# Graph attention layer with feed-forward network and two-expert routing

A Trainium2 kernel in raw Bass, and a series of changes to it. Each change is traced through the code, then its result is given.

The kernel runs as a sequence of blocks in which each engine has its own program and semaphores order the data between them. The first block projects 25 blocks of 128 nodes, and later blocks load the sorted edges into 416 slots of 128 and compute the attention terms. The aggregation block walks the slots in 13 steps of four lots of eight: GPSIMD gathers source rows into `xg`, the vector engine weights them and builds one-hots in `hot5`, the tensor engine sums each slot into one of eight PSUM banks, and the vector engine adds each bank into `acc` or `acc_odd`. Semaphores such as `s_gbfree`, `s_lot`, `s_sum` and `s_sumfree` hand lots and bank halves from one engine to the next. Most large buffers are views of one arena whose columns are reused from block to block, and further blocks apply the feed-forward network and the routed experts.

## The inputs

The reference program's inputs, by name, type and shape:

~~~text
x: float32 [3125, 256]
src: int32 [50000]
dst: int32 [50000]
edge_type_2: int32 [50000]
edge_weight: float32 [50000]
L0_gnn_W_src: float32 [256, 256]
L0_gnn_W_dst: float32 [256, 256]
L0_gnn_att_src: float32 [2, 8, 32]
L0_gnn_att_dst: float32 [2, 8, 32]
L0_gnn_bias: float32 [256]
L0_gnn_ln1_g: float32 [256]
L0_gnn_ln1_b: float32 [256]
L0_gnn_ln2_g: float32 [256]
L0_gnn_ln2_b: float32 [256]
L0_gnn_ffn_W1: float32 [1024, 256]
L0_gnn_ffn_b1: float32 [1024]
L0_gnn_ffn_W2: float32 [256, 1024]
L0_gnn_ffn_b2: float32 [256]
L0_ffn_gate_w: float32 [256, 16]
L0_ffn_gate_b: float32 [16]
L0_ffn_w1: float32 [16, 256, 512]
L0_ffn_b1: float32 [16, 512]
L0_ffn_w2: float32 [16, 512, 256]
L0_ffn_b2: float32 [16, 256]
L0_ffn_gamma: float32 [256]
L0_ffn_beta: float32 [256]
~~~

## The kernel

This version passes the check below. Parts that the changes do not touch are left out, as marked.

~~~python
import concourse.bass as bass
from concourse import mybir
from contextlib import ExitStack
P = 128
N_NODES = 3125
BLOCKS = -(-N_NODES // P)
ROWS = BLOCKS * P
N_EDGES = 50000
EDGE_TILES = -(-N_EDGES // P)
D = 256
KD = D // P
H, C = 8, 32
T = 2
F = 1024
KF = F // P
EXPERTS, FE = 16, 512
KE = FE // P
EPS = 1e-5
LOT = 8
LOTS = 4
STEP = LOTS * LOT
CHUNKS = P // H
PER_CHUNK = -(-(EDGE_TILES + BLOCKS) // CHUNKS)
SLOTS = CHUNKS * PER_CHUNK
STEPS = SLOTS // STEP
SLOT_GROUPS = -(-SLOTS // P)
SCAN = PER_CHUNK * P
NEG = -3.0e38
SUMS = D + 2 * H + 1
ASSIGN = 2 * BLOCKS
TILES = (2 * ROWS + EXPERTS * (P - 1)) // P
GROUP = 5
GT = GROUP * P
# ... lines 34 to 37 left out
ALU = mybir.AluOpType
ACT = mybir.ActivationFunctionType
AX = mybir.AxisListType.X
def take(eng, sem, n=1):
    eng.wait_ge(sem, n)
    eng.sem_inc(sem, -n)
class Chain:
# ... lines 45 to 50 left out
    def also(self, ins):
        ins.then_inc(self.sem, 1)
        self.n += 1
    def close(self):
        self.eng.wait_ge(self.sem, self.n)
        self.eng.sem_inc(self.sem, -self.n)
        self.n = 0
def numbers(nc, eng, row, most):
    _, got = nc.values_load_multi_w_load_instructions(
        row, engines=[eng.engine], min_val=0, max_val=most,
        skip_runtime_bounds_check_because="the numbers are clamped on the chip when they are made")
    return got
def build(nc, a, out, scratch, stages=9):
    ctx = ExitStack()
    with ctx:
        def sem(name):
            return ctx.enter_context(nc.semaphore(name))
        def sb(name, shape, dt=fp32):
            return ctx.enter_context(nc.sbuf_tensor(name, shape, dt))
        banks = [ctx.enter_context(nc.psum_tensor(f"bank{i}", [P, 512], fp32)) for i in range(8)]
# ... lines 71 to 77 left out
        def at(off, *dims, dt=fp32):
            n = 1
            for d in dims:
                n *= d
            assert off + n <= 44000, (off, n)
            v = arena[:, off:off + n]
            if dt != fp32:
                v = v.bitcast(dt)
            if len(dims) == 2:
                v = v.rearrange("p (a b) -> p a b", b=dims[1])
            elif len(dims) == 3:
                v = v.rearrange("p (a b c) -> p a b c", b=dims[1], c=dims[2])
            return v
# ... lines 91 to 97 left out
        PW = D + 4 * H
# ... lines 99 to 125 left out
        s_projd = sem("projections_copied")
        def turn_slot(j):
            return banks[j % 3][:, 0:D].rearrange("p (k n) -> p k n", k=KD)
        s_tab = sem("tables_ready")
# ... lines 130 to 138 left out
        with nc.Block() as block:
            @block.sync
            def _(sp):
                sp.dma_start(xb, a["x"].rearrange("(t p) d -> p t d", p=P)).then_inc(s_x, 16)
                sp.dma_start(wv[:, :, 0:D], a["W_srcT"].rearrange("(k p) n -> p k n", p=P)).then_inc(s_w, 16)
                sp.dma_start(wsrc, a["W_src"].rearrange("(k p) n -> p k n", p=P)).then_inc(s_w, 16)
                sp.dma_start(wdst, a["W_dst"].rearrange("(k p) n -> p k n", p=P)).then_inc(s_w, 16)
                sp.dma_start(att, a["att"].rearrange("(k p) n -> p k n", p=P)).then_inc(s_w, 16)
                sp.wait_ge(s_tab, 1)
                sp.dma_start(scratch["xs"].rearrange("(t p) d -> p t d", p=P), xs).then_inc(s_store, 16)
                sp.dma_start(scratch["xln"].rearrange("(t p) d -> p t d", p=P), xb).then_inc(s_store, 16)
                sp.dma_start(scratch["s"].rearrange("(t p) d -> p t d", p=P), sd[:, :, 0:2 * H]).then_inc(s_store, 16)
                sp.wait_ge(s_store, 48)
            @block.gpsimd
            def _(g):
                link = Chain(g, pool_step)
                link.also(g.memset(ident[:, :], 0.0))
                link.also(g.memset(ones[:, :], 1.0))
                link.also(g.memset(before[:, :], 1.0))
                link.also(g.memset(heads[:, :, :], 1.0))
                link(g.iota(lane[:, :], pattern=[[1, P]], base=0, channel_multiplier=0,
                            allow_small_or_imprecise_dtypes=True))
                link.also(g.iota(part[:, :], pattern=[[1, 1]], base=0, channel_multiplier=1,
                                 allow_small_or_imprecise_dtypes=True))
                link.also(g.affine_select(out=ident[:, :], in_=ident[:, :], compare_op=ALU.not_equal, fill=1.0,
                                          base=0, pattern=[[-1, P]], channel_multiplier=1))
                link.also(g.affine_select(out=before[:, :], in_=before[:, :], compare_op=ALU.is_gt, fill=0.0,
                                          base=0, pattern=[[1, P]], channel_multiplier=-1))
                link(g.affine_select(out=heads[:, :, :], in_=heads[:, :, :], compare_op=ALU.is_ge, fill=0.0,
                                     base=0, pattern=[[P, KD], [-C, H]], channel_multiplier=1))
                link(g.affine_select(out=heads[:, :, :], in_=heads[:, :, :], compare_op=ALU.is_ge, fill=0.0,
                                     base=C - 1, pattern=[[-P, KD], [C, H]], channel_multiplier=-1))
                link.close()
                g.sem_inc(s_const, 1)
            @block.vector
            def _(v):
                link = Chain(v, dve_step)
                v.wait_ge(s_const, 1)
                v.wait_ge(s_w, 64)
                for k in range(KD):
                    for t in range(2 * T):
                        link.also(v.tensor_scalar(attm[:, k, t, :], heads[:, k, :], att[:, k, t:t + 1], None, ALU.mult))
                link.close()
                v.sem_inc(s_attm, 1)
                v.wait_ge(s_x, 16)
                for b in range(BLOCKS):
                    link.also(v.bn_stats(stats[:, b, :], xb[:, b, :]))
                v.wait_ge(dve_step, link.n)
                stats_to_scales(v, link, stats, mean, rstd, tmp1, 1).then_inc(s_var, 1)
                v.wait_ge(s_v, 1)
                v.tensor_copy(wv[:, :, D:], banks[7][:, 0:KD * 4 * H].rearrange("p (k n) -> p k n", k=KD)).then_inc(s_vc, 1)
                v.wait_ge(s_std, 1)
                link(v.reciprocal(rstd, rstd))
                link.close()
                v.sem_inc(s_xlfree, GROUP)
                with v.Fori(0, BLOCKS // GROUP) as g:
                    for j in range(GROUP):
                        b = bass.ds(g * GROUP + j, 1)
                        take(v, s_xlfree)
                        v.tensor_scalar(xl[:, j, :], xb[:, b, :], mean[:, b], rstd[:, b],
                                        ALU.subtract, ALU.mult).then_inc(s_xl, 1)
                for b in range(BLOCKS):
                    link.also(v.tensor_scalar(xb[:, b, :], xb[:, b, :], mean[:, b:b + 1], rstd[:, b:b + 1],
                                              ALU.subtract, ALU.mult))
                v.wait_ge(s_projd, 1)
                link.also(v.tensor_copy(dtab[:, :, 0:2 * H], sd[:, :, 2 * H:4 * H]))
                link(v.tensor_tensor(dtab[:, :, 2 * H:], sd[:, :, 0:H], sd[:, :, 2 * H:3 * H], ALU.add))
                link(v.scalar_tensor_tensor(out=dtab[:, :, 2 * H:], in0=dtab[:, :, 2 * H:], scalar=0.2,
                                            in1=dtab[:, :, 2 * H:], op0=ALU.mult, op1=ALU.max))
                link.close()
                v.sem_inc(s_tab, 1)
            @block.scalar
            def _(s):
                s.wait_ge(s_var, 1)
                s.activation(rstd, rstd, ACT.Sqrt).then_inc(s_std, 1)
                def turned_copy(j):
                    take(s, s_tr)
                    s.activation(xt[:, j, :, :], turn_slot(j), ACT.Copy).then_inc(s_xt, 1)
                def projected_copy(g, j):
                    take(s, s_pj)
                    s.activation(proj[:, bass.ds(g * GROUP + j, 1), :], banks[3 + j][:, 0:PW], ACT.Copy).then_inc(s_pjfree, 1)
                with s.Fori(0, BLOCKS // GROUP) as g:
                    turned_copy(0)
                    for j in range(1, GROUP):
                        turned_copy(j)
                        projected_copy(g, j - 1)
                    projected_copy(g, GROUP - 1)
                s.wait_ge(s_pjfree, GROUP)
                s.sem_inc(s_projd, 1)
            @block.tensor
            def _(pe):
                pe.wait_ge(s_attm, 1)
                for m in range(KD):
                    for w, (wt, c0) in enumerate(((wsrc, 0), (wdst, T))):
                        for k in range(KD):
                            last = pe.matmul(banks[7][:, m * 4 * H + w * 2 * H: m * 4 * H + (w + 1) * 2 * H],
                                             wt[:, k, m * P:(m + 1) * P], attm[:, k, c0:c0 + T, :],
                                             start=(k == 0), stop=(k == KD - 1))
                last.then_inc(s_v, 1)
                pe.wait_ge(s_vc, 1)
                pe.sem_inc(s_pjfree, GROUP)
                def turn(j):
                    take(pe, s_xl)
                    for k in range(KD):
                        last = pe.transpose(turn_slot(j)[:, k, :], xl[:, j, k * P:(k + 1) * P], ident[:, :])
                    last.then_inc(s_tr, 1)
                def project(j):
                    take(pe, s_xt)
                    pe.sem_inc(s_xlfree, 1)
                    take(pe, s_pjfree)
                    for k in range(KD):
                        last = pe.matmul(banks[3 + j][:, 0:PW], xt[:, j, k, :], wv[:, k, :], start=(k == 0), stop=(k == KD - 1))
                    last.then_inc(s_pj, 1)
                with pe.Fori(0, BLOCKS // GROUP) as g:
                    turn(0)
                    for j in range(1, GROUP):
                        turn(j)
                        project(j - 1)
                    project(GROUP - 1)
        if stages == 1:
            return
        AHEAD = (LOTS - 1) * LOT
        src_at = sb("src_at", [P, SLOTS + AHEAD], u32)
        srct_at = sb("srct_at", [P, SLOTS + AHEAD], u32)
        local = sb("local", [P, SLOTS + LOT])
        key = sb("key", [P, SLOTS])
        kind = sb("kind", [P, SLOTS])
        weight = sb("weight", [P, SLOTS])
        blk = sb("blk", [P, SLOTS], i32)
        o = 0
        lastrow_i = at(o, EDGE_TILES, dt=i32)[0:1, :]; o += EDGE_TILES
        lastrow = at(o, EDGE_TILES)[0:1, :]; o += EDGE_TILES
        tilerow = at(o, EDGE_TILES)[0:1, :]; o += EDGE_TILES
        junk = at(o, EDGE_TILES); o += EDGE_TILES
        slot_tile = at(o, SLOT_GROUPS); o += SLOT_GROUPS
        slot_tile_i = at(o, SLOT_GROUPS, dt=u32); o += SLOT_GROUPS
        slot_blk = at(o, SLOT_GROUPS); o += SLOT_GROUPS
        slot_off = at(o, SLOT_GROUPS); o += SLOT_GROUPS
        slot_no = at(o, SLOT_GROUPS); o += SLOT_GROUPS
        diag = at(o, SLOT_GROUPS, P); o += SLOT_GROUPS * P
# ... lines 279 to 298 left out
        with nc.Block() as block:
            @block.sync
            def _(sp):
                sp.dma_start(lastrow_i, a["dst"].rearrange("(a t) e -> a t e", a=1)[:, :, P - 1],
                             allow_slow_non_contiguous=True).then_inc(s_last, 16)
            @block.gpsimd
            def _(g):
                g.iota(tilerow, pattern=[[1, EDGE_TILES]], base=0, channel_multiplier=0,
                       allow_small_or_imprecise_dtypes=True).then_inc(s_iota, 1)
                g.wait_ge(s_iota, 1)
                g.iota(slot_no, pattern=[[P, SLOT_GROUPS]], base=0, channel_multiplier=1,
                       allow_small_or_imprecise_dtypes=True).then_inc(s_iota, 1)
                g.wait_ge(s_stile, 1)
                for i, name in enumerate(("src", "dst", "kind", "weight")):
                    for q in range(SLOT_GROUPS):
                        g.indirect_dma_start(out=raw[i][:, q, :], out_offset=None, in_=a[name],
                                             in_offset=bass.IndirectOffsetOnAxis(ap=slot_tile_i[:, q:q + 1], axis=0)
                                             ).then_inc(s_rec, 16)
            @block.vector
            def _(v):
# ... lines 319 to 357 left out
                for i, dst in enumerate((src_at, srct_at, local, key, kind, weight)):
                    v.wait_ge(s_rt, i + 1)
                    v.tensor_copy(dst[:, 0:SLOTS], banks[2 + i % 2][:, 0:SLOTS]).then_inc(s_rtc, 1)
                v.wait_ge(s_rtc, 6)
            @block.tensor
            def _(pe):
                pe.wait_ge(s_lrow, 1)
                pe.matmul(banks[0][:, 0:EDGE_TILES], ones[0:1, :], lastrow, start=True, stop=True).then_inc(s_lbc, 1)
                pe.wait_ge(s_diag, 1)
                pe.matmul(banks[1][:, :], ones[:, :], diag.rearrange("p q n -> p (q n)"), start=True, stop=True).then_inc(s_bbc, 1)
                pe.wait_ge(s_rows, 1)
                for i, rows in enumerate((rsrc, rsrct, rlocal, rkey, rkind, raw[3])):
                    if i >= 2:
                        pe.wait_ge(s_rtc, i - 1)
                    for q in range(SLOT_GROUPS):
                        last = pe.transpose(banks[2 + i % 2][:, q * P:(q + 1) * P], rows[:, q, :], ident[:, :])
                    last.then_inc(s_rt, 1)
        if stages == 2:
            return
        o = 0
        alpha = at(o, SLOTS, H); o += SLOTS * H
        selfe = at(o, SLOTS, H); o += SLOTS * H
        mx = at(o, SLOTS, H); o += SLOTS * H
        edge_end = o
        sg = at(o, STEP, H); o += STEP * H
        idx_a = at(o, STEP, dt=u32); o += STEP
        hot = at(o, 2, LOT * P); o += 2 * LOT * P
        hotT = at(o, 2, LOT * P); o += 2 * LOT * P
        d0 = at(o, LOT, H); o += LOT * H
        d1 = at(o, LOT, H); o += LOT * H
        nkind = at(o, SLOTS); o += SLOTS
        s_ga = [sem(f"source_terms_gathered{h}") for h in range(LOTS)]
        s_gafree = [sem(f"source_terms_used{h}") for h in range(LOTS)]
        s_idx_a = sem("source_term_numbers_ready")
        s_hot = sem("onehots_ready")
        s_hott = sem("onehots_turned")
        s_hotc = sem("turned_onehots_copied")
        s_dsel = sem("destination_terms_selected")
        s_dfree = sem("destination_terms_used")
        def make_hot(v, buf, sl):
            return v.tensor_tensor(buf.rearrange("p (s n) -> p s n", n=P),
                                   lane[:, :].unsqueeze(1).to_broadcast([P, LOT, P]),
                                   local[:, sl].unsqueeze(2).to_broadcast([P, LOT, P]), ALU.is_equal)
        def gather(g, s_idx, s_done, rows, idx, table):
            with g.Fori(0, STEPS) as i:
                for h in range(LOTS):
                    take(g, s_idx)
                    for n in range(h * LOT, (h + 1) * LOT):
                        g.indirect_dma_start(out=rows[:, n, :], out_offset=None, in_=table,
                                             in_offset=bass.IndirectOffsetOnAxis(ap=idx[:, n:n + 1], axis=0)
                                             ).then_inc(s_done[h], 16)
        def copy_numbers(s, s_free, s_idx, idx, numbers_at, i, h):
            n = h % LOTS * LOT
            take(s, s_free[h % LOTS])
            s.activation(idx[:, n:n + LOT], numbers_at[:, bass.ds(i * STEP + h * LOT, LOT)], ACT.Copy).then_inc(s_idx, 1)
        with nc.Block() as block:
            @block.gpsimd
            def _(g):
                gather(g, s_idx_a, s_ga, sg, idx_a, scratch["s"].rearrange("n (t h) -> (n t) h", t=T))
            @block.vector
            def _(v):
                link = Chain(v, dve_step)
                link(v.tensor_scalar(nkind, kind[:, :], -1.0, 1.0, ALU.mult, ALU.add))
                link.close()
                for h in range(LOTS):
                    v.sem_inc(s_gafree[h], 1)
                make_hot(v, hot[:, 0, :], bass.ds(0, LOT)).then_inc(s_hot, 1)
                with v.Fori(0, STEPS) as i:
                    for h in range(LOTS):
                        sl = bass.ds(i * STEP + h * LOT, LOT)
                        make_hot(v, hot[:, (h + 1) % 2, :], bass.ds(i * STEP + (h + 1) * LOT, LOT)).then_inc(s_hot, 1)
                        take(v, s_dsel)
                        dsel = banks[4 + h % 2][:, 0:LOT * 3 * H].rearrange("p (s n) -> p s n", n=3 * H)
                        link.also(v.tensor_copy(selfe[:, sl, :], dsel[:, :, 2 * H:]))
                        link.also(v.tensor_tensor(d0, dsel[:, :, 0:H], nkind[:, sl].unsqueeze(2).to_broadcast([P, LOT, H]), ALU.mult))
                        link(v.tensor_tensor(d1, dsel[:, :, H:2 * H], kind[:, sl].unsqueeze(2).to_broadcast([P, LOT, H]), ALU.mult))
                        v.sem_inc(s_dfree, 1)
                        link(v.tensor_tensor(d0, d0, d1, ALU.add))
                        v.wait_ge(s_ga[h], (i + 1) * (16 * LOT))
                        link(v.tensor_tensor(d0, d0, sg[:, h * LOT:(h + 1) * LOT, :], ALU.add))
                        v.sem_inc(s_gafree[h], 1)
                        link(v.scalar_tensor_tensor(out=alpha[:, sl, :], in0=d0, scalar=0.2, in1=d0, op0=ALU.mult, op1=ALU.max))
                    link.close()
            @block.scalar
            def _(s):
                def turned_copy(h):
                    for q in range(2):
                        take(s, s_hott)
                        s.activation(hotT[:, h % 2, q * 512:(q + 1) * 512], banks[2 * (h % 2) + q][:, :], ACT.Copy).then_inc(s_hotc, 1)
                for h in range(LOTS - 1):
                    copy_numbers(s, s_gafree, s_idx_a, idx_a, srct_at, 0, h)
                turned_copy(0)
                with s.Fori(0, STEPS) as i:
                    for h in range(LOTS):
                        turned_copy(h + 1)
                        copy_numbers(s, s_gafree, s_idx_a, idx_a, srct_at, i, h + LOTS - 1)
            @block.tensor
            def _(pe):
                def turn(h):
                    take(pe, s_hot)
                    for q in range(2):
                        for j in range(4):
                            last = pe.transpose(banks[2 * (h % 2) + q][:, j * P:(j + 1) * P],
                                                hot[:, h % 2, (4 * q + j) * P:(4 * q + j + 1) * P], ident[:, :])
                        last.then_inc(s_hott, 1)
                pe.sem_inc(s_dfree, 2)
                turn(0)
                with pe.Fori(0, STEPS) as i:
                    for h in range(LOTS):
                        blocks = numbers(nc, pe, blk[0:1, bass.ds(i * STEP + h * LOT, LOT)], BLOCKS - 1)
                        take(pe, s_hotc, 2)
                        take(pe, s_dfree)
                        for j in range(LOT):
                            last = pe.matmul(banks[4 + h % 2][:, j * 3 * H:(j + 1) * 3 * H], hotT[:, h % 2, j * P:(j + 1) * P],
                                             dtab[:, bass.ds(blocks[j], 1), :], start=True, stop=True)
                        last.then_inc(s_dsel, 1)
                        turn(h + 1)
# ... lines 475 to 505 left out
        with nc.Block() as block:
            @block.sync
            def _(sp):
                sp.wait_ge(s_ends, 1)
                sp.dma_start(scratch["ends"], ends).then_inc(s_cr, 16)
                sp.wait_ge(s_cr, 16)
                sp.dma_start(endrow, scratch["ends"].rearrange("(c h) v -> h c v", h=H)).then_inc(s_cr, 16)
                sp.wait_ge(s_crback, 1)
                sp.dma_start(scratch["ends2"].rearrange("(c h) v -> h c v", h=H),
                             ebwd.rearrange("h (c v) -> h c v", v=2)).then_inc(s_cr, 16)
                sp.wait_ge(s_cr, 48)
                sp.dma_start(eback, scratch["ends2"]).then_inc(s_cr, 16)
            @block.vector
            def _(v):
# ... lines 520 to 559 left out
                with v.Fori(0, PER_CHUNK // 2) as i:
                    for u in range(2):
                        v.tensor_copy(backcol[:, u, :], turned[:, bass.ds((2 * i + u) * P, P)]).then_inc(s_bk, 1)
                    for u in range(2):
                        take(v, s_bt)
# ... lines 565 to 568 left out
                link.also(v.tensor_tensor(alpha, alpha, mx, ALU.subtract))
                link.also(v.tensor_tensor(selfe, selfe, mx, ALU.subtract))
                link.also(v.memset(sums_in[:, :, 2 * H:], 1.0))
                link.close()
                v.sem_inc(s_dif, 1)
                v.wait_ge(s_exp, 2)
                link(v.tensor_tensor(alpha, sums_in[:, :, 0:H], weight[:, :].unsqueeze(2).to_broadcast([P, SLOTS, H]), ALU.mult))
                link.close()
            @block.scalar
            def _(s):
                with s.Fori(0, PER_CHUNK // 2) as i:
                    for u in range(2):
                        take(s, s_ptr)
                        s.activation(both[:, :, bass.ds((2 * i + u) * P, P)],
                                     banks[u][:, 0:2 * P].rearrange("p (v e) -> p v e", v=2), ACT.Copy).then_inc(s_pcp, 1)
                s.wait_ge(s_dif, 1)
                s.activation(sums_in[:, :, 0:H], alpha, ACT.Exp).then_inc(s_exp, 1)
                s.activation(sums_in[:, :, H:2 * H], selfe, ACT.Exp).then_inc(s_exp, 1)
            @block.tensor
            def _(pe):
                with pe.Fori(0, PER_CHUNK // 2) as i:
                    for u in range(2):
                        take(pe, s_pack)
                        for w in range(2):
                            last = pe.transpose(banks[u][:, w * P:(w + 1) * P], pack[:, u, w, :], ident[:, :])
                        last.then_inc(s_ptr, 1)
                with pe.Fori(0, PER_CHUNK // 2) as i:
                    for u in range(2):
                        take(pe, s_bk)
                        pe.transpose(banks[4 + u][:, 0:P], backcol[:, u, :], ident[:, :]).then_inc(s_bt, 1)
        if stages == 4:
            return
        o = edge_end + SLOTS * (2 * H + 1)
        xg = at(o, STEP, D); o += STEP * D
        idx_b = at(o, STEP, dt=u32); o += STEP
        hot5 = at(o, 2, LOT * P); o += 2 * LOT * P
        acc_at = 30000
        assert o <= acc_at
        acc = at(acc_at, BLOCKS, SUMS)
        acc_odd = at(acc_at + BLOCKS * SUMS, BLOCKS, SUMS)
        s_gb = [sem(f"source_rows_gathered{h}") for h in range(LOTS)]
        s_gbfree = [sem(f"source_rows_used{h}") for h in range(LOTS)]
        s_lot = sem("lot_weighted")
        s_sum = sem("slot_summed")
        s_sumfree = sem("slot_sum_added")
        s_idx_b = sem("source_row_numbers_ready")
        HB = LOT // 2
        with nc.Block() as block:
            @block.gpsimd
            def _(g):
                gather(g, s_idx_b, s_gb, xg, idx_b, scratch["xs"])
            @block.scalar
            def _(s):
                for h in range(LOTS - 1):
                    copy_numbers(s, s_gbfree, s_idx_b, idx_b, src_at, 0, h)
                with s.Fori(0, STEPS) as i:
                    for h in range(LOTS):
                        copy_numbers(s, s_gbfree, s_idx_b, idx_b, src_at, i, h + LOTS - 1)
            @block.vector
            def _(v):
                for h in range(LOTS):
                    v.sem_inc(s_gbfree[h], 1)
                link = Chain(v, dve_step)
                link.also(v.memset(acc, 0.0))
                link.also(v.memset(acc_odd, 0.0))
                link.close()
                def weigh(i, h):
                    sl = bass.ds(i * STEP + h * LOT, LOT)
                    link.also(make_hot(v, hot5[:, h % 2, :], sl))
                    v.wait_ge(s_gb[h], (i + 1) * (16 * LOT))
                    rows = xg[:, h * LOT:(h + 1) * LOT, :].rearrange("p s (h c) -> p (s h) c", c=C)
                    link.also(v.tensor_tensor(rows, rows, alpha[:, sl, :].rearrange("p s h -> p (s h)").unsqueeze(2).to_broadcast([P, LOT * H, C]), ALU.mult))
                def blocks_of(i, h):
                    return numbers(nc, v, blk[0:1, bass.ds(i * STEP + h * LOT, LOT)], BLOCKS - 1)
                def add(h, blocks):
                    for j in range(LOT):
                        into = (acc, acc_odd)[j % 2][:, bass.ds(blocks[j], 1), :]
                        if j >= 2:
                            v.wait_ge(dve_step, link.n - 1)
                        v.wait_ge(s_sum, j + 1)
                        link.also(v.tensor_tensor(into, into, banks[j][:, 0:SUMS], ALU.add))
                        if j % HB == HB - 1:
                            v.wait_ge(dve_step, link.n)
                            v.sem_inc(s_sumfree, 1)
                    v.sem_inc(s_sum, -LOT)
                    v.sem_inc(s_gbfree[h], 1)
                def weighed():
                    link.close()
                    v.sem_inc(s_lot, 1)
                with v.Fori(0, STEPS) as i:
                    weigh(i, 0)
                    weighed()
                    for h in range(1, LOTS):
                        weigh(i, h)
                        blocks = blocks_of(i, h - 1)
                        weighed()
                        add(h - 1, blocks)
                    add(LOTS - 1, blocks_of(i, LOTS - 1))
                    link.close()
                link(v.tensor_tensor(acc, acc, acc_odd, ALU.add))
                link.close()
            @block.tensor
            def _(pe):
                pe.sem_inc(s_sumfree, 2)
                with pe.Fori(0, STEPS) as i:
                    for h in range(LOTS):
                        take(pe, s_lot)
                        for j in range(LOT):
                            if j % HB == 0:
                                take(pe, s_sumfree)
                            onehot = hot5[:, h % 2, j * P:(j + 1) * P]
                            pe.matmul(banks[j][:, 0:D], onehot, xg[:, h * LOT + j, :], start=True, stop=True)
                            last = pe.matmul(banks[j][:, D:SUMS], onehot, sums_in[:, bass.ds(i * STEP + h * LOT + j, 1), :],
                                             start=True, stop=True)
                            last.then_inc(s_sum, 1)
        if stages == 5:
            return
        h1 = at(0, BLOCKS, D)
        xln = at(BLOCKS * D, BLOCKS, D)
        x1 = at(2 * BLOCKS * D, BLOCKS, D)
        x0 = at(3 * BLOCKS * D, BLOCKS, D)
        o = 4 * BLOCKS * D
        stats = at(o, BLOCKS, 6); o += BLOCKS * 6
        mean = at(o, BLOCKS); o += BLOCKS
        rstd = at(o, BLOCKS); o += BLOCKS
        tmp1 = at(o, BLOCKS); o += BLOCKS
        none_in = at(o, BLOCKS); o += BLOCKS
# ... lines 696 to 701 left out
        fmid = at(acc_at + KD * GT, KF, GT)
        o = acc_at + BLOCKS * SUMS
        vecs = at(o, 6, D); o += 6 * D
        fw1 = at(o, KD, F); o += KD * F
# ... lines 706 to 733 left out
        with nc.Block() as block:
            @block.sync
            def _(sp):
                sp.dma_start(h1, scratch["xs"].rearrange("(t p) d -> p t d", p=P)).then_inc(s_nin, 16)
                sp.dma_start(xln, scratch["xln"].rearrange("(t p) d -> p t d", p=P)).then_inc(s_nin, 16)
                sp.dma_start(x0, a["x"].rearrange("(t p) d -> p t d", p=P)).then_inc(s_nin, 16)
                sp.dma_start(fw1, a["ffn_W1T"].rearrange("(k p) n -> p k n", p=P)).then_inc(s_fw, 16)
                sp.dma_start(fw2, a["ffn_W2T"].rearrange("(k p) n -> p k n", p=P)).then_inc(s_fw, 16)
                sp.wait_ge(s_x1, 1)
                sp.dma_start(scratch["x1"].rearrange("(t p) d -> p t d", p=P), x1).then_inc(s_x1st, 16)
                sp.wait_ge(s_xn, 1)
                sp.dma_start(scratch["xn"].rearrange("(t p) d -> p t d", p=P), h1).then_inc(s_x1st, 16)
                sp.wait_ge(s_x1st, 32)
            @block.scalar
            def _(s):
                for n in range(6):
                    s.dma_start(vecs[:, n, :], a["vecs"][n:n + 1, :].to_broadcast([P, D])).then_inc(s_fw, 16)
                s.dma_start(fb1, a["ffn_b1"]).then_inc(s_fw, 16)
                s.wait_ge(s_var1, 1)
                s.activation(rstd, rstd, ACT.Sqrt).then_inc(s_std1, 1)
                s.wait_ge(s_fw, 16 * 9)
                with s.Fori(0, BLOCKS // GROUP) as i:
                    for q in range(3):
                        take(s, s_ft)
                        n = min(4, KD * GROUP - 4 * q)
                        s.activation(fturn[:, 4 * q:4 * q + n, :], banks[q][:, 0:n * P].rearrange("p (n e) -> p n e", e=P),
                                     ACT.Copy).then_inc(s_ftc, 1)
                    for f in range(KF):
                        for u in range(2):
                            take(s, s_up)
                            s.activation(fmid[:, f, u * half:(u + 1) * half], banks[3 + u][:, 0:half], ACT.Gelu,
                                         bias=fb1[:, f:f + 1]).then_inc(s_gelu, 1)
                s.wait_ge(s_var2, 1)
                s.activation(rstd, rstd, ACT.Sqrt).then_inc(s_std2, 1)
                s.wait_ge(s_var3, 1)
                s.activation(rstd, rstd, ACT.Sqrt).then_inc(s_std3, 1)
            @block.vector
            def _(v):
# ... lines 772 to 896 left out
        with nc.Block() as block:
            @block.sync
            def _(sp):
                sp.dma_start(gw, a["gate_w"].rearrange("(k p) n -> p k n", p=P)).then_inc(s_gw, 16)
                sp.dma_start(gb, a["gate_b"].to_broadcast([P, EXPERTS])).then_inc(s_gw, 16)
                sp.wait_ge(s_zero, 1)
                for n in range(TILES // GROUP):
                    sp.dma_start(scratch["xe"][n * GT:(n + 1) * GT, :].rearrange("(t p) d -> p t d", p=P), zeros).then_inc(s_zst, 16)
            @block.gpsimd
            def _(g):
                g.memset(zeros, 0.0).then_inc(s_zero, 1)
                g.iota(tileno, pattern=[[1, TILES]], base=0, channel_multiplier=0,
                       allow_small_or_imprecise_dtypes=True).then_inc(s_tile, 1)
                g.wait_ge(s_pos, 1)
                g.wait_ge(s_zst, 16 * (TILES // GROUP))
                for j in range(ASSIGN):
                    g.indirect_dma_start(out=scratch["xe"], out_offset=bass.IndirectOffsetOnAxis(ap=pos[:, j:j + 1], axis=0),
                                         in_=xn[:, j % BLOCKS, :], in_offset=None).then_inc(s_scat, 16)
                g.wait_ge(s_scat, 16 * ASSIGN)
            @block.vector
# ... lines 917 to 973 left out
            def _(s):
                with s.Fori(0, BLOCKS) as i:
                    take(s, s_gt)
                    s.activation(gt[:, 0, :, :], banks[0][:, 0:D].rearrange("p (k n) -> p k n", k=KD), ACT.Copy).then_inc(s_gtc, 1)
                s.wait_ge(s_e2, 1)
                s.activation(mixw[:, 1, :], mixw[:, 1, :], ACT.Exp).then_inc(s_e2x, 1)
            @block.tensor
            def _(pe):
                pe.wait_ge(s_gw, 32)
                with pe.Fori(0, BLOCKS) as i:
                    take(pe, s_gx)
                    for k in range(KD):
                        last = pe.transpose(banks[0][:, k * P:(k + 1) * P], gx[:, 0, k * P:(k + 1) * P], ident[:, :])
                    last.then_inc(s_gt, 1)
                    take(pe, s_gtc)
                    for k in range(KD):
                        last = pe.matmul(banks[1][:, 0:EXPERTS], gt[:, 0, k, :], gw[:, k, :], start=(k == 0), stop=(k == KD - 1))
                    last.then_inc(s_lg, 1)
                pe.wait_ge(s_chosen, 1)
                hw = ASSIGN // 2
                for u in range(2):
                    part_of = chosen[:, u * hw:(u + 1) * hw, :].rearrange("p j e -> p (j e)")
                    pe.matmul(banks[2 + u][:, 0:hw * EXPERTS], before[:, :], part_of, start=True, stop=True)
                    last = pe.matmul(banks[4 + u][:, 0:hw * EXPERTS], ones[:, :], part_of, start=True, stop=True)
                last.then_inc(s_ranks, 1)
# ... lines 999 to 1025 left out
        EX = TILES // GROUP
        xe_t = scratch["xe"].rearrange("(t p) d -> p t d", p=P)
        ye_t = scratch["ye"].rearrange("(t p) d -> p t d", p=P)
        with nc.Block() as block:
            @block.sync
            def _(sp):
                sp.dma_start(eb1, a["eb1"]).then_inc(s_ew, 16)
                sp.dma_start(eb2, a["eb2"]).then_inc(s_ew, 16)
                for e in range(EXPERTS):
                    sp.dma_start(ew1[:, e, :].rearrange("p (k f) -> p k f", k=KD), a["ew1"][e].rearrange("(k p) f -> p k f", p=P)).then_inc(s_ew, 16)
                    sp.dma_start(ew2[:, e, :].rearrange("p (k f) -> p k f", k=KE), a["ew2"][e].rearrange("(k p) f -> p k f", p=P)).then_inc(s_ew, 16)
                with sp.Fori(0, EX) as i:
                    for j in range(GROUP):
                        take(sp, s_einfree[j])
                        sp.dma_start(ein[:, j, :], xe_t[:, bass.ds(i * GROUP + j, 1), :]).then_inc(s_ein[j], 16)
            @block.gpsimd
            def _(g):
                with g.Fori(0, EX) as i:
                    for j in range(GROUP):
                        take(g, s_eyc[j])
                        g.dma_start(ye_t[:, bass.ds(i * GROUP + j, 1), :], eout[:, j, :]).then_inc(s_eys[j], 16)
                    for j in range(GROUP):
                        g.wait_ge(s_eys[j], 16 * (i + 1))
                        g.sem_inc(s_eofree[j], 1)
            @block.vector
            def _(v):
                for j in range(GROUP):
                    v.sem_inc(s_einfree[j], 1)
                    v.sem_inc(s_eofree[j], 1)
                with v.Fori(0, EX) as i:
                    for j in range(GROUP):
                        v.tensor_copy(epick[:, j % 2, :], pick[:, bass.ds(i * GROUP + j, 1)].to_broadcast([EXPERTS, P])).then_inc(s_epick, 1)
                        take(v, s_eht)
                        v.tensor_copy(ehturn[:, j % 2, :, :].rearrange("p k n -> p (k n)"), banks[4 + j % 2][:, :]).then_inc(s_ehc, 1)
                        take(v, s_ey)
                        take(v, s_eofree[j])
                        v.sem_inc(s_einfree[j], 1)
                        v.tensor_copy(eout[:, j, :], banks[6 + j % 2][:, 0:D]).then_inc(s_eyc[j], 1)
            @block.scalar
            def _(s):
                with s.Fori(0, EX) as i:
                    for j in range(GROUP):
                        take(s, s_et)
                        s.activation(eturn[:, j % 2, :, :].rearrange("p k n -> p (k n)"), banks[j % 2][:, 0:D], ACT.Copy).then_inc(s_etc, 1)
                        take(s, s_eh)
                        s.activation(ehid[:, j % 2, :], banks[2 + j % 2][:, :], ACT.Relu).then_inc(s_er, 1)
# ... lines 1072 to 1119 left out
        with nc.Block() as block:
            @block.sync
            def _(sp):
                sp.dma_start(x1, scratch["x1"].rearrange("(t p) d -> p t d", p=P)).then_inc(s_c9, 16)
                sp.dma_start(xn, scratch["xn"].rearrange("(t p) d -> p t d", p=P)).then_inc(s_c9, 16)
                for n in range(2):
                    sp.dma_start(evec[:, n, :], a["evecs"][n:n + 1, :].to_broadcast([P, D])).then_inc(s_c9, 16)
                sp.wait_ge(s_fin, 1)
                sp.dma_start(out[0:whole * P, :].rearrange("(t p) d -> p t d", p=P), ya[:, 0:whole, :]).then_inc(s_out, 16)
                sp.dma_start(out[whole * P:, :], ya[0:N_NODES - whole * P, whole, :]).then_inc(s_out, 16)
                sp.wait_ge(s_out, 32)
            @block.gpsimd
            def _(g):
                for j in range(ASSIGN):
                    g.indirect_dma_start(out=(ya, yb)[j // BLOCKS][:, j % BLOCKS, :], out_offset=None, in_=scratch["ye"],
                                         in_offset=bass.IndirectOffsetOnAxis(ap=pos[:, j:j + 1], axis=0)).then_inc(s_y, 16)
            @block.vector
            def _(v):
                link = Chain(v, dve_step)
                v.wait_ge(s_c9, 64)
                v.wait_ge(s_y, 16 * ASSIGN)
                link.also(v.tensor_tensor(ya, ya, mixw[:, 0, :].unsqueeze(2).to_broadcast([P, BLOCKS, D]), ALU.mult))
                link(v.tensor_tensor(yb, yb, mixw[:, 1, :].unsqueeze(2).to_broadcast([P, BLOCKS, D]), ALU.mult))
                link(v.tensor_tensor(ya, ya, yb, ALU.add))
                link(v.tensor_tensor(ya, ya, xn, ALU.add))
                for b in range(BLOCKS):
                    link.also(v.bn_stats(stats[:, b, :], ya[:, b, :]))
                v.wait_ge(dve_step, link.n)
                stats_to_scales(v, link, stats, mean, rstd, tmp1, 1).then_inc(s_var9, 1)
                v.wait_ge(s_std9, 1)
                link(v.reciprocal(rstd, rstd))
                for b in range(BLOCKS):
                    link.also(v.tensor_scalar(ya[:, b, :], ya[:, b, :], mean[:, b:b + 1], rstd[:, b:b + 1], ALU.subtract, ALU.mult))
                v.wait_ge(dve_step, link.n)
                link(v.tensor_tensor(ya, ya, spread(evec[:, 0, :]), ALU.mult))
                link(v.tensor_tensor(ya, ya, spread(evec[:, 1, :]), ALU.add))
                link(v.tensor_tensor(ya, ya, x1, ALU.add))
                link.close()
                v.sem_inc(s_fin, 1)
            @block.scalar
            def _(s):
                s.wait_ge(s_var9, 1)
                s.activation(rstd, rstd, ACT.Sqrt).then_inc(s_std9, 1)
_IN = ["x", "W_srcT", "W_src", "W_dst", "att", "src", "dst", "kind", "weight"]
def kernel(**inputs):
# ... lines 1165 to 1186 left out
    a = {k: nc.dram_tensor("in_" + k, v.shape, mybir.dt.from_np(v.dtype), kind="ExternalInput").ap() for k, v in arrays.items()}
    f32 = mybir.dt.float32
    KIND = "Internal"
    scratch = {k: nc.dram_tensor(k + "_t", s, f32, kind=KIND).ap() for k, s in
               {"xs": (ROWS, D), "xln": (ROWS, D), "s": (ROWS, 2 * H), "ends": (P, 4), "ends2": (P, 2),
                "x1": (ROWS, D), "xn": (ROWS, D), "xe": (TILES * P, D), "ye": (TILES * P, D)}.items()}
    out = nc.dram_tensor("out", (N_NODES, D), f32, kind="ExternalOutput").ap()
# ... lines 1194 to 1197 left out
~~~

## The check

Each version is built for the chip and then run in the instruction-level simulator with its race detector on. The run must end, and the outputs must be finite and agree with the reference within bounds. A version can fail by a data race (a PSUM bank conflict among them), a semaphore race, a deadlock, NaN or inf, wrong values, a read of memory that it has not written, or a refusal by the build. The simulator fills memory that was never written with NaN and refuses most reads of bytes that still belong to an earlier tile.

## Change 1, to the kernel above

~~~diff
--- before.py
+++ after.py
@@ -257,7 +257,7 @@
                     project(GROUP - 1)
         if stages == 1:
             return
-        AHEAD = (LOTS - 1) * LOT
+        AHEAD = LOTS * LOT
         src_at = sb("src_at", [P, SLOTS + AHEAD], u32)
         srct_at = sb("srct_at", [P, SLOTS + AHEAD], u32)
         local = sb("local", [P, SLOTS + LOT])
@@ -607,27 +607,40 @@
         acc = at(acc_at, BLOCKS, SUMS)
         acc_odd = at(acc_at + BLOCKS * SUMS, BLOCKS, SUMS)
         s_gb = [sem(f"source_rows_gathered{h}") for h in range(LOTS)]
-        s_gbfree = [sem(f"source_rows_used{h}") for h in range(LOTS)]
         s_lot = sem("lot_weighted")
         s_sum = sem("slot_summed")
         s_sumfree = sem("slot_sum_added")
         s_idx_b = sem("source_row_numbers_ready")
+        s_part = sem("partial_sums_copied")
+        s_partfree = sem("partial_sums_added")
         HB = LOT // 2
+        parts = at(SLOTS * H, 4, HB, SUMS)
         with nc.Block() as block:
             @block.gpsimd
             def _(g):
                 gather(g, s_idx_b, s_gb, xg, idx_b, scratch["xs"])
             @block.scalar
             def _(s):
-                for h in range(LOTS - 1):
-                    copy_numbers(s, s_gbfree, s_idx_b, idx_b, src_at, 0, h)
+                def row_numbers(i, h):
+                    n = h % LOTS * LOT
+                    s.activation(idx_b[:, n:n + LOT], src_at[:, bass.ds(i * STEP + h * LOT, LOT)], ACT.Copy).then_inc(s_idx_b, 1)
+                for h in range(LOTS):
+                    row_numbers(0, h)
+                s.sem_inc(s_sumfree, 2)
                 with s.Fori(0, STEPS) as i:
                     for h in range(LOTS):
-                        copy_numbers(s, s_gbfree, s_idx_b, idx_b, src_at, i, h + LOTS - 1)
+                        for q in range(2):
+                            take(s, s_partfree)
+                            for j in range(HB):
+                                take(s, s_sum)
+                                s.activation(parts[:, 2 * (h % 2) + q, j, :], banks[HB * q + j][:, 0:SUMS], ACT.Copy).then_inc(act_step, 1)
+                            take(s, act_step, HB)
+                            s.sem_inc(s_sumfree, 1)
+                            s.sem_inc(s_part, 1)
+                        row_numbers(i, h + LOTS)
             @block.vector
             def _(v):
-                for h in range(LOTS):
-                    v.sem_inc(s_gbfree[h], 1)
+                v.sem_inc(s_partfree, 4)
                 link = Chain(v, dve_step)
                 link.also(v.memset(acc, 0.0))
                 link.also(v.memset(acc_odd, 0.0))
@@ -638,23 +651,22 @@
                     v.wait_ge(s_gb[h], (i + 1) * (16 * LOT))
                     rows = xg[:, h * LOT:(h + 1) * LOT, :].rearrange("p s (h c) -> p (s h) c", c=C)
                     link.also(v.tensor_tensor(rows, rows, alpha[:, sl, :].rearrange("p s h -> p (s h)").unsqueeze(2).to_broadcast([P, LOT * H, C]), ALU.mult))
+                def weighed():
+                    link.close()
+                    v.sem_inc(s_lot, 1)
                 def blocks_of(i, h):
                     return numbers(nc, v, blk[0:1, bass.ds(i * STEP + h * LOT, LOT)], BLOCKS - 1)
                 def add(h, blocks):
                     for j in range(LOT):
+                        if j % HB == 0:
+                            take(v, s_part)
                         into = (acc, acc_odd)[j % 2][:, bass.ds(blocks[j], 1), :]
                         if j >= 2:
                             v.wait_ge(dve_step, link.n - 1)
-                        v.wait_ge(s_sum, j + 1)
-                        link.also(v.tensor_tensor(into, into, banks[j][:, 0:SUMS], ALU.add))
+                        link.also(v.tensor_tensor(into, into, parts[:, 2 * (h % 2) + j // HB, j % HB, :], ALU.add))
                         if j % HB == HB - 1:
                             v.wait_ge(dve_step, link.n)
-                            v.sem_inc(s_sumfree, 1)
-                    v.sem_inc(s_sum, -LOT)
-                    v.sem_inc(s_gbfree[h], 1)
-                def weighed():
-                    link.close()
-                    v.sem_inc(s_lot, 1)
+                            v.sem_inc(s_partfree, 1)
                 with v.Fori(0, STEPS) as i:
                     weigh(i, 0)
                     weighed()
~~~

In the aggregation block this change has the scalar engine copy each slot's sums from `banks` into a new buffer `parts`, from which the vector engine adds, and removes `s_gbfree`. Two things are to be checked: whether the initial credits on `s_sumfree` match the two bank halves that are free at the start, and whether `idx_b` and `xg` are refilled only after their last readers have finished.

PE takes one credit of `s_sumfree` at each `j % HB == 0`, so two per lot, one for `banks` 0-3 and one for 4-7. The diff adds `s.sem_inc(s_sumfree, 2)` on the scalar engine, and `pe.sem_inc(s_sumfree, 2)` still stands in the PE program: four credits for two halves. Lot 0 uses two, and lot 1 can use the other two before any copy returns one.

Lot 1's other wait, `take(pe, s_lot)`, is met after `weigh(i, 1)`, ahead of the `add` for lot 0 that takes `s_part`. Through `s_gb[1]` it reaches back only to `row_numbers(0, 1)`, which precedes the scalar copies. So lot 1's matmul into `banks[0]` and lot 0's `ACT.Copy` out of it are unordered, a collision of two engines in one bank and quadrant by the Trainium skill (PSUM — Partial Sum Buffer).

At the second place, `row_numbers(i, h + LOTS)` follows eight `take(s, s_sum)` for lot `h`, whose matmuls followed the `s_gb[h]` wait. Refills of `idx_b` and `xg` are ordered; the bank reuse is not.

Verdict: it fails with a data race.

Result: the version failed with a data race.

~~~text
PsumBankConflict: PSUM bank conflict (core 0): PE WRITE(bank0) and the earlier Activation READ(bank0) both use PSUM bank 0, partitions 0-31, and nothing orders them: the earlier instruction is Activation instruction #245 and engine PE is only synchronized with Activation instructions through #242. Two engines may not access one 2048-byte PSUM bank within the same 32-partition quadrant at the same time, reads included and whether or not their bytes overlap (here partitions 0-127 on Activation and 0-127 on PE): the bank is one single-ported RAM per partition and the hardware does not arbitrate. On trn2 the NEFF runs to completion and NRT reports TRAINIUM_NC_ERROR_TYPE_PSUM_COLLISION (NRT_EXEC_COMPLETED_WITH_ERR, code 1004), a colliding read can return corrupted data and a colliding Activation or DVE write is mostly dropped; measured for every pairing of a PE write, an Activation read or write and a DVE read or write in one block, clean across quadrants and across banks. Order the two with a semaphore wait, or put them on different banks. (neuron-cc's scheduler fences such pairs, in a pass concourse does not run; Tile serializes the accesses to each PSUM bank.)
[cut]
~~~

## Change 2, to the kernel above

~~~diff
--- before.py
+++ after.py
@@ -257,7 +257,7 @@
                     project(GROUP - 1)
         if stages == 1:
             return
-        AHEAD = (LOTS - 1) * LOT
+        AHEAD = LOTS * LOT
         src_at = sb("src_at", [P, SLOTS + AHEAD], u32)
         srct_at = sb("srct_at", [P, SLOTS + AHEAD], u32)
         local = sb("local", [P, SLOTS + LOT])
@@ -612,22 +612,36 @@
         s_sum = sem("slot_summed")
         s_sumfree = sem("slot_sum_added")
         s_idx_b = sem("source_row_numbers_ready")
+        s_part = sem("partial_sums_copied")
+        s_partfree = sem("partial_sums_added")
         HB = LOT // 2
+        parts = at(SLOTS * H, 4, HB, SUMS)
         with nc.Block() as block:
             @block.gpsimd
             def _(g):
                 gather(g, s_idx_b, s_gb, xg, idx_b, scratch["xs"])
             @block.scalar
             def _(s):
-                for h in range(LOTS - 1):
-                    copy_numbers(s, s_gbfree, s_idx_b, idx_b, src_at, 0, h)
+                def row_numbers(i, h):
+                    n = h % LOTS * LOT
+                    s.activation(idx_b[:, n:n + LOT], src_at[:, bass.ds(i * STEP + h * LOT, LOT)], ACT.Copy).then_inc(s_idx_b, 1)
+                for h in range(LOTS):
+                    row_numbers(0, h)
+                s.sem_inc(s_sumfree, 2)
                 with s.Fori(0, STEPS) as i:
                     for h in range(LOTS):
-                        copy_numbers(s, s_gbfree, s_idx_b, idx_b, src_at, i, h + LOTS - 1)
+                        for q in range(2):
+                            take(s, s_partfree)
+                            for j in range(HB):
+                                take(s, s_sum)
+                                s.activation(parts[:, 2 * (h % 2) + q, j, :], banks[HB * q + j][:, 0:SUMS], ACT.Copy).then_inc(act_step, 1)
+                            take(s, act_step, HB)
+                            s.sem_inc(s_sumfree, 1)
+                            s.sem_inc(s_part, 1)
+                        row_numbers(i, h + LOTS)
             @block.vector
             def _(v):
-                for h in range(LOTS):
-                    v.sem_inc(s_gbfree[h], 1)
+                v.sem_inc(s_partfree, 4)
                 link = Chain(v, dve_step)
                 link.also(v.memset(acc, 0.0))
                 link.also(v.memset(acc_odd, 0.0))
@@ -638,23 +652,22 @@
                     v.wait_ge(s_gb[h], (i + 1) * (16 * LOT))
                     rows = xg[:, h * LOT:(h + 1) * LOT, :].rearrange("p s (h c) -> p (s h) c", c=C)
                     link.also(v.tensor_tensor(rows, rows, alpha[:, sl, :].rearrange("p s h -> p (s h)").unsqueeze(2).to_broadcast([P, LOT * H, C]), ALU.mult))
+                def weighed():
+                    link.close()
+                    v.sem_inc(s_lot, 1)
                 def blocks_of(i, h):
                     return numbers(nc, v, blk[0:1, bass.ds(i * STEP + h * LOT, LOT)], BLOCKS - 1)
                 def add(h, blocks):
                     for j in range(LOT):
+                        if j % HB == 0:
+                            take(v, s_part)
                         into = (acc, acc_odd)[j % 2][:, bass.ds(blocks[j], 1), :]
                         if j >= 2:
                             v.wait_ge(dve_step, link.n - 1)
-                        v.wait_ge(s_sum, j + 1)
-                        link.also(v.tensor_tensor(into, into, banks[j][:, 0:SUMS], ALU.add))
+                        link.also(v.tensor_tensor(into, into, parts[:, 2 * (h % 2) + j // HB, j % HB, :], ALU.add))
                         if j % HB == HB - 1:
                             v.wait_ge(dve_step, link.n)
-                            v.sem_inc(s_sumfree, 1)
-                    v.sem_inc(s_sum, -LOT)
-                    v.sem_inc(s_gbfree[h], 1)
-                def weighed():
-                    link.close()
-                    v.sem_inc(s_lot, 1)
+                            v.sem_inc(s_partfree, 1)
                 with v.Fori(0, STEPS) as i:
                     weigh(i, 0)
                     weighed()
@@ -669,7 +682,6 @@
                 link.close()
             @block.tensor
             def _(pe):
-                pe.sem_inc(s_sumfree, 2)
                 with pe.Fori(0, STEPS) as i:
                     for h in range(LOTS):
                         take(pe, s_lot)
~~~

This change moves the copying of slot sums out of `banks` to the scalar engine, which writes `parts` for the vector engine to add and refills `idx_b` without `s_gbfree`. Two things are to be checked: whether each lot of `idx_b` and `xg` is overwritten only after its gather and matmuls have finished, and whether `parts` covers only arena columns whose earlier contents are no longer needed.

`row_numbers(i, h + LOTS)` rewrites the eight columns of lot `h` in `idx_b` after eight `take(s, s_sum)`. Each `s_sum` comes from a slot's second matmul, and matmuls complete in program order by the Trainium skill (TensorE: Matmul & The Clock Gate). Those matmuls followed `s_lot`, raised after `s_gb[h]` reached `(i + 1) * (16 * LOT)`, so all eight gathers had landed. The next gather into that lot of `xg` needs the new `s_idx_b`. The last numbers read end at column 384 + 56 + 8 = 448, which is `SLOTS + AHEAD`; the kernel above already reads past `SLOTS` up to its own `SLOTS + AHEAD`, and the fill of those columns is among the lines left out.

`parts` holds 4 * 4 * 273 = 4368 columns, 3328 to 7695: all of `selfe` and 1040 columns of `mx`. `alpha` ends at 3327 and `xg` starts at 17056. The subtractions close before `s_dif`, and the vector engine passes `v.wait_ge(s_exp, 2)` before `v.sem_inc(s_partfree, 4)`, which the first copy must take.

Four credits match four halves of `parts`. Two credits on `s_sumfree` match two bank halves, each returned after `take(s, act_step, HB)`. `weigh` rewrites a half of `hot5` after the `add` of the lot that last used it, and that `add` takes `s_part`, which follows the lot's `s_sum`.

Verdict: it passes the check.

Result: the version passed the check.

## Change 3, on top of change 2

This one passes the check and is taken as given; later changes start from it.

~~~diff
--- before.py
+++ after.py
@@ -607,7 +607,6 @@
         acc = at(acc_at, BLOCKS, SUMS)
         acc_odd = at(acc_at + BLOCKS * SUMS, BLOCKS, SUMS)
         s_gb = [sem(f"source_rows_gathered{h}") for h in range(LOTS)]
-        s_gbfree = [sem(f"source_rows_used{h}") for h in range(LOTS)]
         s_lot = sem("lot_weighted")
         s_sum = sem("slot_summed")
         s_sumfree = sem("slot_sum_added")
~~~

## Change 4, on top of change 3

~~~diff
--- before.py
+++ after.py
@@ -658,8 +658,6 @@
                     return numbers(nc, v, blk[0:1, bass.ds(i * STEP + h * LOT, LOT)], BLOCKS - 1)
                 def add(h, blocks):
                     for j in range(LOT):
-                        if j % HB == 0:
-                            take(v, s_part)
                         into = (acc, acc_odd)[j % 2][:, bass.ds(blocks[j], 1), :]
                         if j >= 2:
                             v.wait_ge(dve_step, link.n - 1)
~~~

This change removes the `take(v, s_part)` that `add` performs before each half of a lot's sums. Two things are to be checked: whether each read of `parts` by the vector engine is ordered after the scalar engine's copy into it, and whether each credit on `s_partfree` is returned only for a half of `parts` that has been filled and then added.

The scalar engine fills a half of `parts` with four `ACT.Copy` instructions, takes `HB` = 4 from `act_step` in one wait, and then raises `s_part`. In `add`, the remaining waits are on `dve_step`, which counts the vector engine's own instructions. The `add` for lot 0 runs after `weigh(i, 0)` and `weigh(i, 1)`. Their waits on `s_gb[0]` and `s_gb[1]` reach back on the scalar engine to `row_numbers(0, 0)` and `row_numbers(0, 1)`, both issued before the first copy. So the first `v.tensor_tensor(into, into, parts[...], ALU.add)`, with `h` = 0 and `j` = 0, reads the slot of `parts` that the scalar engine fills from `banks[0]`, and nothing orders that read after the write.

At the second place, `v.sem_inc(s_partfree, 1)` now follows adds that may have used an unfilled half, so a credit no longer means that its sums were consumed. `s_part` is raised 13 * 4 * 2 = 104 times and never taken. This second fault follows the first, since the credit comes only after four such reads.

Verdict: it fails with a data race.

Result: the version failed with a data race.

~~~text
RaceCondition: Single-core race (core 0)
READ(arena) without proper synchronization with prior op WRITE(arena) which is Activation instruction #245, but this READ is only synchronized with Activation instructions through #242.
Prior Instruction I-1870 : ACT Activation out=[dt.float32@arena_set+3328:[[44000, 128], [1, 273]]] in=[dt.float32@bank0_set:[[512, 128], [1, 273]], 0, 1, 0] func=ActivationFunctionType.Copy  update:S[act_step]++1
Current Instruction I-2113 : DVE TensorTensor out=[dt.float32@arena_set:R[DVE_tmp_2120][[44000, 128], [1, 273]]] in=[dt.float32@arena_set:R[DVE_tmp_2120][[44000, 128], [1, 273]], dt.float32@arena_set+3328:[[44000, 128], [1, 273]]] op=AluOpType.add  update:S[dve_step]++1
~~~
